# A change to a kernel

A Trainium2 kernel in raw Bass. Each change is traced through the code before it is run; then its result is given, and at the end why.

## The inputs

The reference program's inputs, by name, type and shape:

~~~text
x: float32 [8, 32, 512]
ctx_4096: float32 [8, 512, 512]
L0_xattn_W_lin1: float32 [64, 256]
L0_xattn_b_lin1: float32 [64]
L0_xattn_W_lin2: float32 [64, 256]
L0_xattn_b_lin2: float32 [64]
L0_xattn_W_conv1: float32 [32, 64]
L0_xattn_W_conv2: float32 [64, 64]
L0_xattn_W_conv3: float32 [32, 128]
L0_attn_bv_q: float32 [4, 128]
L0_attn_bv_k: float32 [4, 128]
L0_attn_bv_v: float32 [4, 128]
L0_ffn_w12: float32 [1024, 512]
L0_ffn_b12: float32 [1024]
L0_ffn_w3: float32 [512, 512]
L0_ffn_b3: float32 [512]
~~~

## The kernel

This version passes the check below. Parts that the changes do not touch are left out, as marked.

~~~python
from contextlib import ExitStack
from math import log, sqrt
import numpy as np
import concourse.bass as bass
from concourse import mybir
from concourse.alu_op_type import AluOpType as ALU
ACT = mybir.ActivationFunctionType
AX = mybir.AxisListType
F32 = mybir.dt.float32
F16 = mybir.dt.float16
BF16 = mybir.dt.bfloat16
I32 = mybir.dt.int32
B, C, N = 8, 32, 512
BH = 4
HALVES = B // BH
M = 4
K = 10
HEADS = 4
BITS = 10
NT = N // 128
CMP = 2 * B + BH
EPS = 1e-5
G = 12
ROWS = G * K
SPAN = G + K - 1
COLS = HEADS * SPAN
# ... lines 27 to 29 left out
SW = 528
# ... lines 31 to 33 left out
OUTS = (32, 64)
LAST_ROWS = (N - (STEPS - 1) * G) * K
def constants():
# ... lines 37 to 48 left out
    for _ in range(3):
        part = short(rest)
# ... lines 51 to 69 left out
def build(nc, d):
    ctx = ExitStack()
    with ctx:
# ... lines 73 to 76 left out
        bank = [ctx.enter_context(nc.psum_tensor(f"bank{i}", [128, 512], F32)) for i in range(8)]
        chunk_dram = nc.dram_tensor("chunk_scratch", (4, CMP * N), BF16, kind="Internal").ap()
        split_dram = nc.dram_tensor("split_scratch", (2, 2, B * N), F32, kind="Internal").ap()
# ... lines 80 to 83 left out
        headmask = sb("headmask", [128, HEADS], F32)
        iota = sb("iota", [128, N], F16)
        ident16 = sb("ident16", [128, 128], F16)
# ... lines 87 to 89 left out
        wv_hi = [sb(f"wv_hi{l}", [128, OUTS[l]], F16) for l in range(2)]
        wv_lo = [sb(f"wv_lo{l}", [128, OUTS[l]], F16) for l in range(2)]
        wcen = [sb(f"wcen{l}", [128, BH * OUTS[l]], F32) for l in range(2)]
        wdif = [sb(f"wdif{l}", [128, BH * OUTS[l]], F32) for l in range(2)]
# ... lines 94 to 100 left out
        cen16 = sb("cen16", [128, N], F16)
        cen32 = sb("cen32", [128, N], F32)
        fT = sb("fT", [128, 2, 512], F16)
# ... lines 104 to 107 left out
        ranks = sb("ranks", [128, M * B * NT], F32)
        counts = sb("counts", [128, CMP * NT], F32)
        lst = sb("lst", [128, 6], F32)
        xq = sb("xq", [128, 2, BH * ROWS], F16)
        dif = sb("dif", [128, 2, BH * COLS], F32)
        mx = sb("mx", [128, 2, BH * HEADS], F32)
        ex = sb("ex", [128, 2, BH * COLS], F32)
        sm = sb("sm", [128, 2, BH * HEADS], F32)
        rs = sb("rs", [128, 2, BH * HEADS], F32)
# ... lines 117 to 122 left out
        VW = HEADS * (SW - 3)
        SET = 2 * BH * HEADS * SW + 2 * BH * SW + 2 * BH * NPAD
        AREA = 2 * M * NT * N + 2 * SET + 2 * VW
        arena = sb("arena", [128, AREA], BF16)
        at_, operands = 0, []
        for width in (CMP * N, CMP * N, CMP * 128, CMP * 128):
            operands.append(arena[:, at_:at_ + width])
            at_ += width
        RA, RB, LA, LB = operands
        def carver(v, at):
            def take(count, dt=F32):
                nonlocal at
                n = count * (2 if dt == F32 else 1)
                at += n
# ... lines 137 to 143 stand in the diff
            klo.append(take(BH * HEADS * SW, F16).rearrange("p (b c) -> p b c", b=BH))
            Sx.append(take(BH * SW).rearrange("p (b s) -> p b s", b=BH))
            Frep.append(take(BH * NPAD).rearrange("p (b n) -> p b n", b=BH))
        vT = take(2 * VW, F16).rearrange("p (a c) -> p a c", a=2)
        take = carver(arena, 2 * M * NT * N + SET)
        key_rows = take(4 * 2 * N).rearrange("p (s a n) -> p s a n", s=4, a=2)
        low_dif = take(8 * N).rearrange("p (s n) -> p s n", s=8)
        XK, T1, T2, XH = (take(3 * 64).bitcast(I32).rearrange("p (w a j) -> p w a j", w=3, a=2) for _ in range(4))
        T3 = take(4 * 64).bitcast(I32).rearrange("p (c j) -> p c j", c=4)
        split = take(2 * 64).rearrange("p (c j) -> p c j", c=2)
        xyz, xyz_r, xyz_up = (take(3 * 32).rearrange("p (c j) -> p c j", c=3) for _ in range(3))
        xyz_q = take(3 * 32).bitcast(I32).rearrange("p (c j) -> p c j", c=3)
        to_points = take(3 * 128)[0:3 * B, :]
        wfull, wback = ([take(OUTS[l]) for l in range(2)] for _ in range(2))
        crd = ymax[0:3 * B, 0, 0:N]
        cs = sb("cs", [3 * B, 16], F32)
# ... lines 160 to 162 left out
        split_rows = ex[0:2 * B * NT, :, :].rearrange("p a b -> p (a b)")[:, 0:256].rearrange("p (a n) -> p a n", a=2)
        s_hi = sb("s_hi", [128, SW], F16)
        s_lo = sb("s_lo", [128, SW], F16)
        own = sb("own", [128, 2, 2 * B * NT], F32)
        take = carver(arena, 0)
        w12T = take(4 * 1024).rearrange("p (k m) -> p k m", k=4)
        w3T = take(4 * 512).rearrange("p (k m) -> p k m", k=4)
        bind, sgb = (take(3 * N).rearrange("p (a n) -> p a n", a=3) for _ in range(2))
        b12 = sb("b12", [128, 8], F32)
        F2 = take(2 * N).rearrange("p (a n) -> p a n", a=2)
        tmp = take(2 * N).rearrange("p (a n) -> p a n", a=2)
        b3row, causal = take(N), take(128)
        qkv = take(3 * N).rearrange("p (a n) -> p a n", a=3)
        qkT = take(8 * 128).rearrange("p (a n) -> p a n", a=8)
        sg = take(4 * 128).rearrange("p (a n) -> p a n", a=4)
        sgm = take(4 * 128).rearrange("p (a n) -> p a n", a=4)
        xn = take(2 * N).rearrange("p (a n) -> p a n", a=2)
        xnT = take(4 * 256).rearrange("p (a n) -> p a n", a=4)
        gate = take(4 * 256).rearrange("p (a n) -> p a n", a=4)
        x4T = take(4 * 256).rearrange("p (a n) -> p a n", a=4)
        outb = take(2 * N).rearrange("p (a n) -> p a n", a=2)
        res = take(2 * N).rearrange("p (a n) -> p a n", a=2)
# ... lines 185 to 187 left out
        S = {name: sem(name) for name in (
# ... lines 189 to 193 left out
            "f0_ready f1_ready f2_ready fT_psum fT_hi fT_lo onehot sorted_psum sorted_sb sorted_low key_hi key_lo "
            "cen_done z_psum z_ready vT_psum vT_hi vT_lo "
# ... lines 196 to 201 left out
        def chain(eng, name):
            count = [0]
            def link(ins):
                count[0] += 1
                ins.then_inc(S[name], 1)
                eng.wait_ge(S[name], count[0])
            return link
        PEEL = 6
        def pipeline(eng, p, step, lag, inserts):
            def insert(t):
                for work in inserts.get(t, ()):
                    work()
            for t in range(PEEL):
# ... lines 215 to 230 stand in the diff
            if not isinstance(t, int) or 0 <= t < STEPS:
                stage(p, t, k)
            elif t < 0 < p:
                stage(p - 1, STEPS + t, k)
        def features_ready(eng, u, l):
            eng.wait_ge(S["f0_ready" if l == 0 else "f1_ready"], 1 if l == 0 else u + 1)
        def freed(eng, s, name, lag=2):
            if not isinstance(s, int) or s >= lag:
                eng.wait_ge(S[name], s + 1 - lag)
        def past(eng, q, name, each=1):
            if q >= 2:
                eng.wait_ge(S[name], each * STEPS * (q - 1))
        OWN_AT = 10
        PASSES = [(u, l) for l in range(2) for u in range(HALVES)]
        Z_BEFORE = [0, 1, 2, 4, 6]
# ... lines 246 to 268 stand in the diff
            return bass.AP(v.tensor, v.offset, [v.ap[0]] + step_list)
        def by_head(v):
            return v.rearrange("p (b s h) -> p b h s", b=BH, h=HEADS)
        def heads(v):
# ... lines 273 to 277 left out
        SORT_BANK = (6, 7)
        VAL_BANK, Y_BANK = 4, 5
        @block.sync
        def _(sp):
# ... lines 282 to 285 left out
            for b in range(B):
# ... lines 287 to 292 left out
            for dst, name in ((ident, "c_ident"), (headmask, "c_headmask"), (iota, "c_iota")):
                sp.dma_start(dst[:, :], d[name]).then_inc(S["consts"], 16)
            for l in range(2):
                src = d[f"wc{l}T"]
                sp.dma_start(wconvT[l].rearrange("k (r o) -> k r o", o=OUTS[l]),
                             bass.AP(src.tensor, src.offset, [src.ap[0], [0, 128 // OUTS[l]], src.ap[1]]))\
# ... lines 299 to 301 left out
            def constant_rows(v, rows, row):
                tiles = v.shape[1] == CMP * 128
                reps, words = (CMP, 64) if tiles else (1, v.shape[1] // 2)
                src = d["c_key_rows"][row:row + 1, :]
                for r in rows:
                    sp.dma_start(v[r::32, :].bitcast(I32).rearrange("g (b n) -> g b n", b=reps),
                                 bass.AP(src.tensor, src.offset, [[64 if tiles else 0, NT], [0, reps], [1, words]]))\
# ... lines 309 to 313 left out
            def operands_in(j0, j1, name):
                for i, (R, L, r, l) in enumerate(((RB, LB, 0, 2), (RA, LA, 0, 3), (RA, LA, 1, 4), (RA, LA, 2, 5))):
                    src = chunk_dram[i:i + 1, N * j0:N * j1]
                    sp.dma_start(R[r::32, N * j0:N * j1], bass.AP(src.tensor, src.offset, [[0, NT], src.ap[1]]))\
                        .then_inc(S[name], 16)
                    sp.dma_start(L[l::32, 128 * j0:128 * j1].rearrange("g (j n) -> g j n", n=128),
                                 src[0].rearrange("(j g n) -> g j n", g=NT, n=128)).then_inc(S[name], 16)
            sp.wait_ge(S["chunks_done"], 1)
            for m in range(2):
                sp.dma_start(chunk_dram[:, B * N * m:B * N * (m + 1)].rearrange("c (p j) -> p c j", j=32),
# ... lines 324 to 348 left out
            for p, (u, l) in enumerate(PASSES):
                F = features(u, l)
# ... lines 351 to 374 left out
        def _(pool):
# ... lines 376 to 380 left out
            for b in range(BH):
                o = slice(C * b, C * b + C)
                r = 64 * (b % 2)
                for dst, src in ((w3bd[o, 0, o], d["w3cT"][0:C, :]), (w3bd[o, 1, o], d["w3cT"][C:2 * C, :]),
                                 (w3bd[r:r + 64, 2 + b // 2, o], d["w3cT"][2 * C:4 * C, :])):
                    pool.dma_start(dst, src).then_inc(S["weights"], 16)
# ... lines 387 to 389 left out
            def lower_differences(j):
                i, slot, half = j - BH, j % 4, j % 2
# ... lines 392 to 400 left out
            for k in range(2):
                g.memset(Sx[k][:, :, 0:LEFT], 0.0)
                g.memset(Sx[k][:, :, LEFT + N + 4:SW], 0.0).then_inc(S["zeroed"], 1)
                g.memset(Frep[k][:, :, N:NPAD], 0.0).then_inc(S["zeroed"], 1)
            def form_x(p, t, k):
                s = STEPS * p + t
                sx, fr = Sx[p % 2], Frep[p % 2]
                freed(pool, s, "sc_ready")
                if isinstance(t, int) and t == 0:
                    pool.wait_ge(S[f"frep{p % 2}"], 16 * 16 * (p // 2 + 1))
                    pool.wait_ge(S["sorted_sb"], 3 * BH * (p + 1))
                src = window(sx[:, 0, :], G * t, [[SW, BH], [1, G], [1, K]])
                cen = window(fr[:, 0, :], G * t, [[NPAD, BH], [1, G], [0, K]])
                out = xq[:, k, :].rearrange("p (b n i) -> p b n i", b=BH, n=G)
                ins = g.tensor_tensor(out, src, cen, ALU.subtract)
                if isinstance(t, int) and t == 0:
                    ins.then_inc(S["x_main"], 1)
                    pool.wait_ge(S["x_main"], p + 1)
                    for n in range(LEFT):
                        w = LEFT - n
                        ins = g.tensor_tensor(out[:, :, n, 0:w], window(sx[:, 0, :], n + K, [[SW, BH], [0, w]]),
                                              window(fr[:, 0, :], n, [[NPAD, BH], [0, w]]), ALU.subtract)
# ... lines 423 to 426 left out
            def normalise(p, t, k):
# ... lines 428 to 430 left out
                g.tensor_tensor(by_head(at[0:ROWS, k, :]), by_head(ex[0:ROWS, k, :]),
                                spread(heads(rs[0:ROWS, k, :]), SPAN), ALU.mult).then_inc(S["a_ready"], 1)
            def step(p, t, k):
                if isinstance(t, int) and t + 1 >= STEPS:
                    if t + 1 == STEPS and p + 1 < len(PASSES):
                        form_x(p + 1, 0, 1 - k)
                else:
                    form_x(p, t + 1, 1 - k)
                behind(normalise, p, t - 1, 1 - k)
            form_x(0, 0, 0)
            for p in range(len(PASSES)):
                pipeline(pool, p, step, 1, {})
        @block.scalar
        def _(act):
# ... lines 445 to 451 left out
            act.wait_ge(S["dve_link"], 3)
            act.wait_ge(S["consts"], 16 * 3)
            nc.scalar.copy(ident16[:, :], ident[:, :]).then_inc(S["ident16_ready"], 1)
            def prepare(q, j):
# ... lines 456 to 462 stand in the diff
                        past(act, q, "v_psum")
                    n = 3 * (BH * q + b)
                    nc.scalar.copy(Sx[par][:, b, LEFT:LEFT + N], bank[SORT_BANK[b % 2]][:, :]).then_inc(S["sorted_sb"], 1)
                    act.wait_ge(S["sorted_sb"], n + 1)
                    nc.scalar.copy(Sx[par][:, b, LEFT + N:LEFT + N + 4],
                                   window(Sx[par][:, b, :], LEFT + N - 1, [[0, 4]])).then_inc(S["sorted_sb"], 1)
                    act.wait_ge(S["sorted_sb"], n + 2)
# ... lines 470 to 485 stand in the diff
                    nc.scalar.activation(z[:, par, g, 0:N], bank[7][:, :], ACT.Identity, bias=bias[l][:, 0:1])\
                        .then_inc(S["z_ready"], 1)
                if j == 0:
                    features_ready(act, u, l)
                    if q:
                        act.wait_ge(S["z_psum"], Z_BEFORE[q])
                    nc.scalar.copy(cen16[:, :], features(u, l)).then_inc(S["cen_done"], 1)
                    act.wait_ge(S["cen_done"], 2 * q + 1)
                    nc.scalar.copy(cen32[:, :], cen16[:, :]).then_inc(S["cen_done"], 1)
# ... lines 495 to 511 stand in the diff
                    act.wait_ge(S["v_psum"], STEPS * p)
                nc.scalar.copy(vT[:, 0, VCW * c:VCW * c + VCW], bank[6 + c % 2][:, 0:VCW]).then_inc(S["vT_hi"], 1)
            def gates(u):
                for m in range(4):
# ... lines 516 to 518 left out
            def after(u, j):
                if j in (1, 2, 7):
                    root(1)
                    if u == 1 and j == 2:
                        gates(0)
                elif j == 4:
                    for a in range(2):
                        act.wait_ge(S["att_T"], 2 * u + a + 1)
                        nc.scalar.copy(qkT[:, 4 * a:4 * a + 4, :], four(bank[6 + a][:, :])).then_inc(S["att_Tc"], 1)
                elif j == 5:
                    act.wait_ge(S["att_sc"], u + 1)
                    nc.scalar.activation(sg[:, :, :], four(bank[6][:, :]), ACT.Sigmoid, scale=4.0 * 128 ** -0.5)\
                        .then_inc(S["att_sg"], 1)
                elif j == 9:
                    act.wait_ge(S["ffn_T"], u + 1)
                    nc.scalar.copy(xnT[:, :, 128 * u:128 * u + 128], four(bank[6][:, :])).then_inc(S["ffn_Tc"], 1)
            for l in range(2):
                O = OUTS[l]
                act.wait_ge(S["folded"], 2 * l + 1)
                link(nc.scalar.activation(wfull[l], bank[0][:, 0:O], ACT.Copy, scale=W_SCALE))
                link(nc.scalar.copy(wv_hi[l][:, :], wfull[l]))
                nc.scalar.copy(wback[l], wv_hi[l][:, :]).then_inc(S["fold_taken"], 1)
                act.wait_ge(S["folded"], 2 * l + 2)
                for b in range(BH):
                    r = slice(C * b, C * b + C)
                    nc.scalar.copy(wcen[l][r, O * b:O * b + O], bank[1][r, 0:O])
                    nc.scalar.mul(wdif[l][r, O * b:O * b + O], bank[1][r, 64:64 + O], -1.0)
# ... lines 546 to 552 stand in the diff
                for nt in range(NT):
                    ins = nc.scalar.activation(bank[i4 + nt][:, :], bank[i4 + nt][:, :], ACT.Sign,
                                               accum_out=counts[:, bass.ds(NT * j + nt, 1)])
                ins.then_inc(S["act_counted"], 1)
# ... lines 557 to 563 stand in the diff
                act.wait_ge(S["d_ready"], s + 1)
                freed(act, s, "a_ready")
                nc.scalar.activation(ex[0:ROWS, k, :], dif[0:ROWS, k, :], ACT.Exp, scale=HEAD_SCALE)\
                    .then_inc(S["e_ready"], 1)
            def factors(p, t, k):
# ... lines 569 to 573 left out
                nc.scalar.activation(val[:, k, 0:BH * O], bank[VAL_BANK][0:COLS, 0:BH * O],
                                     ACT.Copy, scale=1.0 / W_SCALE).then_inc(S["v_sb"], 1)
            def step(p, t, k):
                behind(exponentials, p, t, k)
                behind(factors, p, t - 2, k)
            for p in range(len(PASSES)):
                first = {ROOT_AT: [lambda p=p: root(PASSES[p - 1][1] + 1)]} if p else {}
                pipeline(act, p, step, 2, spare_work(p, first, value_columns, prepare, after))
            root(2)
            for j in range(AFTER):
                after(1, j)
            gates(1)
        @block.tensor
        def _(pe):
            def cols(v, start, n):
                return v[:, bass.ds(start, n)]
            def prepare(q, j):
# ... lines 591 to 614 stand in the diff
                        pe.wait_ge(S["sorted_sb"], 3 * BH * q)
                        pe.wait_ge(S["vT_lo"], VC * min(q, 2))
                    for nt in range(NT):
# ... lines 618 to 635 stand in the diff
                    pe.wait_ge(S["sorted_sb"], 3 * BH * (p + 1))
                else:
                    pe.wait_ge(S["vT_lo"], n - 1)
                for i, (w, keys) in enumerate(((wv_hi, khi), (wv_lo, khi), (wv_hi, klo))):
                    for b in range(BH):
                        ins = nc.tensor.matmul(bank[6 + c % 2][C * b:C * b + C, 0:VCW], w[0][:, :],
                                               keys[p % 2][:, b, VCW * c:VCW * c + VCW], start=(i == 0), stop=(i == 2))
# ... lines 643 to 656 left out
            def after(u, j):
                if j == 0:
                    if u == 0:
                        pe.wait_ge(S["weights"], 16 * (3 * BH + 1))
                        pe.wait_ge(S["sorted_sb"], 3 * BH * len(PASSES))
                    else:
                        pe.wait_ge(S["ffn_Tc"], 1)
                    parts = (FX[:, u, :], F1[:, u, :], F2[:, 0, :], F2[:, 1, :])
                    for i, f in enumerate(parts):
                        if i >= 2:
                            pe.wait_ge(S["f2_ready"], 2 * u + i - 1)
                        ins = nc.tensor.matmul(bank[6][:, :], w3bd[:, i, :], f, start=(i == 0), stop=(i == 3))
                    ins.then_inc(S["h3_psum"], 1)
                elif j == 3:
                    pe.wait_ge(S["att_in"], u + 1)
                    for a in range(2):
                        for h in range(4):
                            ins = nc.tensor.transpose(bank[6 + a][:, 128 * h:128 * h + 128],
                                                      qkv[:, a, 128 * h:128 * h + 128], ident[:, :])
                        ins.then_inc(S["att_T"], 1)
                elif j == 4:
                    pe.wait_ge(S["att_Tc"], 2 * u + 2)
                    for h in range(4):
                        ins = nc.tensor.matmul(bank[6][:, 128 * h:128 * h + 128], qkT[:, 4 + h, :], qkT[:, h, :],
                                               start=True, stop=True)
                    ins.then_inc(S["att_sc"], 1)
                    if u == 1:
                        ffn_out(0, 0)
                        ffn_out(0, 1)
                elif j == 6:
                    pe.wait_ge(S["att_m"], u + 1)
                    for h in range(4):
                        ins = nc.tensor.matmul(bank[7][:, 128 * h:128 * h + 128], sgm[:, h, :],
                                               qkv[:, 2, 128 * h:128 * h + 128], start=True, stop=True)
                    ins.then_inc(S["att_o"], 1)
                    if u == 1:
                        ffn_out(0, 2)
                        ffn_out(0, 3)
                elif j == 8:
                    pe.wait_ge(S["ffn_x"], u + 1)
                    for c in range(4):
                        ins = nc.tensor.transpose(bank[6][:, 128 * c:128 * c + 128], xn[:, u, 128 * c:128 * c + 128],
                                                  ident[:, :])
                    ins.then_inc(S["ffn_T"], 1)
# ... lines 701 to 707 left out
            for l in range(2):
# ... lines 709 to 711 left out
                for m in range(M):
                    slot = PERMS[l].index(m)
                    ins = nc.tensor.matmul(bank[0][C * m:C * m + C, 0:O], wlin[l][:, 4 * C + slot:8 * C:4],
                                           wconvT[l][:, 0:O], start=True, stop=True)
                ins.then_inc(S["folded"], 1)
                for b in range(BH):
                    for kind in range(2):
                        for slot in range(M):
                            nc.tensor.matmul(bank[1][C * b:C * b + C, 64 * kind:64 * kind + O],
                                             wlin[l][:, 4 * C * kind + slot:4 * C * (kind + 1):4],
                                             wconvT[l][:, 0:O], start=(slot == 0), stop=(slot == M - 1))
                nc.tensor.matmul(bank[1][:, 128:129], wconvT[l], blin[l][:, :], start=True, stop=True)\
# ... lines 724 to 731 stand in the diff
                    for nt in range(NT):
                        g = slice(32 * nt, 32 * nt + rows)
                        ins = nc.tensor.matmul(bank[4 * (j % 2) + nt][:, :], L[g, 128 * j:128 * j + 128],
                                               R[g, N * j:N * j + N], start=(part == 0), stop=(part == 1))
                ins.then_inc(S["cmp_ready"], 1)
            pe.wait_ge(S["chunk_in"], 16 * 8)
            pe.wait_ge(S["key_rows_in"], 16 * 12)
            pe.wait_ge(S["z_ready"], 1)
            for j in range(OWN_AT):
                compare(j)
            pe.wait_ge(S["act_counted"], OWN_AT - 1)
            pe.wait_ge(S["split_in"], 16)
            for a in range(2):
                ins = nc.tensor.transpose(bank[0][:, 64 * a:64 * a + 64], split_rows[:, a, :], ident[0:64, 0:64])
            ins.then_inc(S["own_psum"], 1)
            pe.wait_ge(S["own_ready"], 1)
            for j in range(OWN_AT, CMP):
                if j == 2 * B:
                    pe.wait_ge(S["chunk_h_in"], 16 * 8)
                compare(j)
# ... lines 752 to 758 stand in the diff
                edge = isinstance(t, int) and t == 0
                freed(pe, s, "d_ready")
                sc = bank[k][0:ROWS, 0:BH * COLS]
                rows = 3 * G if edge else G
                msk = (edge_mask if edge else inner_mask)[:, :]
                msk = bass.AP(msk.tensor, msk.offset, [msk.ap[0], [0, BH], [1, SPAN], [0, HEADS]])
                nc.tensor.matmul(sc, rows_ind[0:rows, :], msk, start=True, stop=False, skip_group_check=True)
                if edge:
                    pe.wait_ge(S["key_hi"], BH * (p + 1))
                    pe.wait_ge(S["key_lo"], BH * (p + 1))
                pe.wait_ge(S["x_ready"], s + 1)
                for b in range(BH):
                    for keys in (khi[par], klo[par]):
                        ins = nc.tensor.matmul(sc[:, COLS * b:COLS * b + COLS], xq[:, k, ROWS * b:ROWS * b + ROWS],
                                               cols(keys[:, b, :], HEADS * G * t, COLS), start=False,
# ... lines 774 to 783 left out
            def values(p, t, k):
                l, par = PASSES[p][1], p % 2
                s, O = STEPS * p + t, OUTS[l]
                freed(pe, s, "v_sb", 1)
                o = bank[VAL_BANK][0:COLS, 0:BH * O]
                if l == 0:
                    if isinstance(t, int) and t < VC:
                        pe.wait_ge(S["vT_lo"], VC * p + t + 1)
                    for a in range(2):
                        ins = nc.tensor.matmul(o, cols(vT[:, a, :], HEADS * G * t, COLS), ident16[:, :],
                                               start=(a == 0), stop=(a == 1))
                else:
                    for b in range(BH):
                        hi, lo = (cols(keys[:, b, :], HEADS * G * t, COLS) for keys in (khi[par], klo[par]))
                        for i, (w, keys) in enumerate(((wv_hi, hi), (wv_lo, hi), (wv_hi, lo))):
                            ins = nc.tensor.matmul(o[:, O * b:O * b + O], keys, w[l][:, :],
                                                   start=(i == 0), stop=(i == 2))
                ins.then_inc(S["v_psum"], 1)
            def products(p, t, k):
# ... lines 803 to 807 left out
                for b in range(BH):
                    r, c = (C * b, 0) if l == 0 else (64 * (b % 2), ROWS * (b // 2))
# ... lines 810 to 813 left out
            def step(p, t, k):
                behind(scores, p, t, k)
                behind(turn, p, t - 2, k)
                behind(values, p, t - 2, k)
                behind(products, p, t - 3, 1 - k)
# ... lines 819 to 840 left out
        def _(dve):
# ... lines 842 to 882 left out
            dve.wait_ge(S["points_in"], 16 * B)
# ... lines 884 to 933 left out
            for l in range(2):
                dve.wait_ge(S["fold_taken"], 2 * l + 1)
                v.tensor_tensor(wv_lo[l][:, :], wfull[l], wback[l], ALU.subtract).then_inc(S["folded_low"], 1)
            def fT_low(q):
                v.tensor_tensor(fT[:, 1, :], bank[6][:, :], fT[:, 0, :], ALU.subtract).then_inc(S["fT_lo"], 1)
# ... lines 939 to 958 left out
            for sh, src, dst in ((1, t1, t2), (2, t2, t3), (4, t3, t1), (8, t1, t2)):
                link(v.scalar_tensor_tensor(dst, src, sh, src, SHR, XOR))
# ... lines 961 to 967 left out
            v.tensor_scalar(split[:, 0, :], T3[:, 0, :], float(2 ** 15), None, ALU.mult)
# ... lines 969 to 974 left out
            for j in range(BH, 2 * B):
                i, slot, half = j - BH, j % 4, j % 2
                dve.wait_ge(S[f"rows_in{slot}"], 16 * (i // 4) + 16)
                for nt in range(NT):
                    dve.wait_ge(S["low_ready"], NT * i + nt + 1)
                    c, r = NT * j + nt, 2 * B * NT + NT * j + nt
                    ins = v.scalar_tensor_tensor(low_dif[:, 4 * half + nt, :], key_rows[:, slot, 0, :],
                                                 own[:, 0, c:c + 1], low_dif[:, 4 * half + nt, :],
                                                 ALU.subtract, ALU.is_lt, accum_out=ranks[:, r:r + 1])
                ins.then_inc(S["dve_counted"], 1)
            dve.wait_ge(S["act_counted"], CMP)
            dve.wait_ge(S["dve_counted"], 2 * B - BH)
            v.tensor_scalar(ranks[:, 0:CMP * NT], counts[:, :], -0.5, 0.5 * (N - 1), ALU.mult, ALU.add)\
                .then_inc(S["ranked"], 1)
            dve.wait_ge(S["ranked"], 1)
# ... lines 990 to 1022 stand in the diff
                v.tensor_tensor(vT[:, 1, w], bank[6 + c % 2][:, 0:VCW], vT[:, 0, w], ALU.subtract)\
                    .then_inc(S["vT_lo"], 1)
            def finish(p):
                u, l = PASSES[p]
                inverse_root(l + 1)
                for g in range(l + 1):
                    y = ymax_of(p)[:, g, 0:N]
                    link(v.tensor_scalar(y, y, mv[:, g, 0:1], rstd[:, g:g + 1],
                                         ALU.subtract, ALU.mult))
                    dst = F1[:, u, :] if l == 0 else F2[:, g, :]
                    v.scalar_tensor_tensor(dst, y, 0.2, y, ALU.mult, ALU.max)\
                        .then_inc(S["f1_ready" if l == 0 else "f2_ready"], 1)
            def stats(src):
                link(v.bn_stats(lst[:, :], src))
                to_root(v.bn_aggr(mv[:, 0, :], lst[:, :]))
            def gated(u):
                w = slice(128 * u, 128 * u + 128)
                for m in range(4):
                    dve.wait_ge(S["ffn_g"], 4 * u + m + 1)
                    v.scalar_tensor_tensor(x4T[:, m, w], bank[m][:, 128:256], b12[:, 4 + m:5 + m], gate[:, m, w],
                                           ALU.add, ALU.mult).then_inc(S["ffn_x4"], 1)
# ... lines 1044 to 1046 left out
            def after(u, j):
                x = X[:, u, :]
                if j == 0 and u == 0:
                    dve.wait_ge(S["bind_in"], 16 * 5)
                    wb, sgn = (a.rearrange("p a (h e) -> p (a h) e", h=4) for a in (bind, sgb))
                    link(v.tensor_reduce(alpha[:, :], wb, AX.X, ALU.add, apply_absolute_value=True))
                    link(v.tensor_scalar(alpha[:, :], alpha[:, :], 1.0 / 128, None, ALU.mult))
                    link(v.tensor_scalar(sgn, wb, 0.0, 2.0, ALU.is_ge, ALU.mult))
                    link(v.tensor_scalar(sgn, sgn, -1.0, None, ALU.add))
                    link(v.tensor_tensor(sgn, sgn, spread(alpha[:, :], 128), ALU.mult))
                    link(v.tensor_tensor(sgn, sgn, wb, ALU.subtract))
                    link(v.tensor_tensor(wb, sgn, wb, ALU.add))
                elif j == 1:
                    dve.wait_ge(S["h3_psum"], u + 1)
                    stats(bank[6][:, :])
                elif j == 2:
                    inverse_root(1)
                    link(v.tensor_scalar(tmp[:, 0, :], bank[6][:, :], mv[:, 0, 0:1], rstd[:, 0:1], ALU.subtract, ALU.mult))
                    link(v.scalar_tensor_tensor(tmp[:, 1, :], tmp[:, 0, :], 0.2, tmp[:, 0, :], ALU.mult, ALU.max))
                    link(v.tensor_tensor(x, x, tmp[:, 1, :], ALU.add))
                    stats(x)
                elif j == 3:
                    inverse_root(1)
                    link(v.tensor_scalar(xn[:, u, :], x, mv[:, 0, 0:1], rstd[:, 0:1], ALU.subtract, ALU.mult))
                    for a in range(3):
                        ins = v.tensor_tensor(qkv[:, a, :], xn[:, u, :], bind[:, a, :], ALU.mult)
                    ins.then_inc(S["att_in"], 1)
                    if u == 1:
                        gated(0)
                elif j == 5:
                    dve.wait_ge(S["att_sg"], u + 1)
                    v.tensor_tensor(sgm[:, :, :], sg[:, :, :], window(causal, 0, [[0, 4], [1, 128]]), ALU.mult)\
                        .then_inc(S["att_m"], 1)
                elif j == 7:
                    dve.wait_ge(S["att_o"], u + 1)
                    link(v.tensor_tensor(x, bank[7][:, :], x, ALU.add))
                    stats(x)
                elif j == 8:
                    inverse_root(1)
                    v.tensor_scalar(xn[:, u, :], x, mv[:, 0, 0:1], rstd[:, 0:1], ALU.subtract, ALU.mult)\
                        .then_inc(S["ffn_x"], 1)
                    v.tensor_tensor(res[:, u, :], x, b3row, ALU.add).then_inc(S["x_updated"], 1)
                    if u == 1:
                        dve.wait_ge(S["x_updated"], 2)
                        ffn_store(0)
            for j in range(PREP):
                prepare(0, j)
            def softmax_in(p, t, k):
# ... lines 1095 to 1100 left out
                v.tensor_tensor(by_head(dif[0:ROWS, k, :]), sc,
                                spread(heads(mx[0:ROWS, k, :]), SPAN), ALU.subtract).then_inc(S["d_ready"], 1)
# ... lines 1103 to 1110 left out
            def outputs(p, t, k):
                l, par = PASSES[p][1], p % 2
                s, w = STEPS * p + t, ROWS * (l + 1)
                dve.wait_ge(S["y_psum"], s + 1)
                if isinstance(t, int) and t == 0:
                    dve.wait_ge(S["z_ready"], Z_BEFORE[p + 1])
# ... lines 1117 to 1119 left out
                v.tensor_tensor(by_point(ys[:, k, 0:w]), by_point(bank[Y_BANK][:, 0:w]),
                                window(z[:, par, 0, :], G * t, [[NPAD, l + 1], [1, G], [0, K]]), ALU.add)\
# ... lines 1122 to 1133 left out
                dve.wait_ge(S["var_ready"], variances[0])
            def step(p, t, k):
                behind(outputs, p, t - 4, k)
                behind(softmax_sum, p, t - 1, 1 - k)
# ... lines 1138 to 1144 stand in the diff
                after(1, j)
            gated(1)
            ffn_store(1)
def kernel(**inputs):
# ... lines 1149 to 1166 left out
    d["out"] = nc.dram_tensor("out", (B, C, N), F32, kind="ExternalOutput").ap()
# ... lines 1168 to 1170 left out
~~~

## The check

Each version is built for the chip and then run in the instruction-level simulator with its race detector on. The run must end, and the outputs must be finite and agree with the reference within bounds. A version can fail by a data race, a semaphore race, a deadlock, NaN or inf, wrong values, a read of memory that it has not written, or a refusal by the build. The simulator fills memory that was never written with NaN and refuses most reads of bytes that still belong to an earlier tile.

## Change 1, to the kernel above

~~~diff
--- before.py
+++ after.py
@@ -137,7 +137,7 @@
                 return v[:, at - n:at].bitcast(dt)
             return take
         take = carver(arena, 0)
-        perm = take(2 * M * NT * N, F16).rearrange("p (s j r) -> p s j r", s=4, r=N)
+        perm = take(2 * M * NT * N, F16).rearrange("p (s m r) -> p s m r", s=8, r=N)
         khi, klo, Sx, Frep = [], [], [], []
         for _ in range(2):
             khi.append(take(BH * HEADS * SW, F16).rearrange("p (b c) -> p b c", b=BH))
@@ -215,16 +215,18 @@
                 step(p, t, (p + t) % 2)
                 insert(t)
             end = STEPS - 1
-            cuts = [PEEL] + [t + 1 for t in sorted(inserts) if PEEL <= t < end - 1] + [end]
-            for lo, hi in zip(cuts, cuts[1:]):
-                if hi - lo == 2:
-                    step(p, lo, p % 2)
-                    step(p, lo + 1, 1 - p % 2)
-                else:
-                    with eng.Fori(lo // 2, hi // 2) as i:
+            busy = [i for i in range(PEEL // 2, end // 2) if 2 * i in inserts or 2 * i + 1 in inserts]
+            lo = PEEL // 2
+            for pair in busy + [end // 2]:
+                if lo < pair:
+                    with eng.Fori(lo, pair) as i:
                         step(p, 2 * i, p % 2)
                         step(p, 2 * i + 1, 1 - p % 2)
-                insert(hi - 1)
+                if pair < end // 2:
+                    for t in (2 * pair, 2 * pair + 1):
+                        step(p, t, (p + t) % 2)
+                        insert(t)
+                lo = pair + 1
             for t in range(end, STEPS + (lag if p == len(PASSES) - 1 else 0)):
                 step(p, t, (p + t) % 2)
         def behind(stage, p, t, k):
@@ -246,23 +248,23 @@
         ROOT_AT, FINISH_AT = 4, 5
         VC = 5
         VCW = VW // VC
-        PREP = 12
+        PREP = 24
         AFTER = 10
         def features(u, l):
             return FX[:, u, :] if l == 0 else F1[:, u, :]
         def ymax_of(p):
             return (ymax[:, 0:1], ymax[:, 1:2], ymax[:, 2:4], ymax[:, 0:2])[p]
-        def spare_work(p, first, values, prepare, after):
+        def spare_work(p, first, values, prepare, after, behind_by=0):
             plan = {t: list(work) for t, work in first.items()}
             if PASSES[p][1] == 0:
                 for c in range(VC):
-                    plan.setdefault(c, []).append(lambda c=c: values(p, c))
+                    plan.setdefault(c + behind_by, []).append(lambda c=c: values(p, c))
             if p + 1 < len(PASSES):
                 for j in range(PREP):
-                    plan[7 + 2 * j] = [lambda j=j: prepare(p + 1, j)]
+                    plan.setdefault(7 + j, []).append(lambda j=j: prepare(p + 1, j))
             else:
                 for j in range(AFTER):
-                    plan[7 + 2 * j] = [lambda j=j: after(0, j)]
+                    plan.setdefault(7 + 2 * j, []).append(lambda j=j: after(0, j))
             return plan
         def window(base, n0, step_list):
             v = base[:, bass.ds(n0, 1)]
@@ -456,7 +458,7 @@
                 u, l = PASSES[q]
                 par = q % 2
                 def sorted_out(b):
-                    act.wait_ge(S["sorted_psum"], 2 * (BH * q + b + 1))
+                    act.wait_ge(S["sorted_psum"], NT * (BH * q + b + 1))
                     if b == 0:
                         act.wait_ge(S["zeroed"], 5)
                         past(act, q, "x_ready")
@@ -470,16 +472,14 @@
                     if q or b:
                         act.wait_ge(S["sorted_low"], BH * q + b)
                     nc.scalar.copy(s_hi[:, :], Sx[par][:, b, :]).then_inc(S["sorted_sb"], 1)
-                    for h in range(HEADS):
-                        ins = nc.scalar.activation(khi[par][:, b, h::HEADS], Sx[par][:, b, :], ACT.Copy,
-                                                   scale=headmask[:, h:h + 1])
-                    ins.then_inc(S["key_hi"], 1)
-                def keys_low(b):
+                def by_heads(keys, src, b, h0, name):
+                    for h in (h0, h0 + 1):
+                        ins = nc.scalar.activation(keys[par][:, b, h::HEADS], src, ACT.Copy, scale=headmask[:, h:h + 1])
+                    if h0:
+                        ins.then_inc(S[name], 1)
+                def keys_low(b, h0):
                     act.wait_ge(S["sorted_low"], BH * q + b + 1)
-                    for h in range(HEADS):
-                        ins = nc.scalar.activation(klo[par][:, b, h::HEADS], s_lo[:, :], ACT.Copy,
-                                                   scale=headmask[:, h:h + 1])
-                    ins.then_inc(S["key_lo"], 1)
+                    by_heads(klo, s_lo[:, :], b, h0, "key_lo")
                 def z_out(g):
                     act.wait_ge(S["z_psum"], Z_BEFORE[q] + g + 1)
                     past(act, q, "ys_done")
@@ -495,17 +495,22 @@
                 elif j == 1:
                     act.wait_ge(S["fT_psum"], q + 1)
                     if q:
-                        act.wait_ge(S["sorted_psum"], 2 * BH * q)
+                        act.wait_ge(S["sorted_psum"], NT * BH * q)
                     nc.scalar.copy(fT[:, 0, :], bank[6][:, :]).then_inc(S["fT_hi"], 1)
-                elif j == 2:
+                elif j == 3:
                     z_out(0)
-                elif j == 3 and l == 1:
+                elif j == 6 and l == 1:
                     z_out(1)
-                elif 4 <= j < 4 + 2 * BH:
-                    if j % 2 == 0:
-                        sorted_out(j // 2 - 2)
-                    elif q or j // 2 < 4:
-                        keys_low(j // 2 - 2)
+                for b in range(BH):
+                    at_ = j - 7 - NT * b
+                    if at_ in (3, 4) and (q or b < 2):
+                        keys_low(b, 2 * (at_ - 3))
+                for b in range(BH):
+                    at_ = j - 7 - NT * b
+                    if at_ == 0:
+                        sorted_out(b)
+                    elif at_ in (1, 2):
+                        by_heads(khi, Sx[par][:, b, :], b, 2 * (at_ - 1), "key_hi")
             def value_columns(p, c):
                 act.wait_ge(S["vT_psum"], VC * p + c + 1)
                 if p:
@@ -546,7 +551,7 @@
                 nc.scalar.copy(bias[l][:, :], bank[1][:, 128:129]).then_inc(S["fold_taken"], 1)
                 if l == 0:
                     root(2)
-            for j in range(3):
+            for j in range(4):
                 prepare(0, j)
             def count(j, i4):
                 act.wait_ge(S["cmp_ready"], j + 1)
@@ -557,7 +562,7 @@
             with act.Fori(0, CMP // 2) as i:
                 count(2 * i, 0)
                 count(2 * i + 1, 4)
-            for j in range(3, PREP):
+            for j in range(4, PREP):
                 prepare(0, j)
             def exponentials(p, t, k):
                 s = STEPS * p + t
@@ -591,24 +596,24 @@
                 u, l = PASSES[q]
                 par = q % 2
                 F = features(u, l)
-                def sort(b, half):
-                    n = 2 * (BH * q + b) + half
+                def sort(b, nt):
+                    n = NT * (BH * q + b) + nt
                     pe.wait_ge(S["onehot"], n + 1)
-                    if b >= 2 and half == 0:
+                    if b >= 2 and nt == 0:
                         pe.wait_ge(S["sorted_sb"], 3 * (BH * q + b - 2) + 1)
-                    for i in range(2):
-                        nt = 2 * half + i
-                        for part in range(2):
-                            for m in range(M):
-                                ins = nc.tensor.matmul(bank[SORT_BANK[b % 2]][C * m:C * m + C, :],
-                                                       fT[:, part, 128 * nt + C * b:128 * nt + C * b + C],
-                                                       perm[:, n % 4, 2 * m + i, :],
-                                                       start=(nt == 0 and part == 0), stop=(nt == NT - 1 and part == 1))
+                    for part in range(2):
+                        for m in range(M):
+                            ins = nc.tensor.matmul(bank[SORT_BANK[b % 2]][C * m:C * m + C, :],
+                                                   fT[:, part, 128 * nt + C * b:128 * nt + C * b + C],
+                                                   perm[:, n % 8, m, :],
+                                                   start=(nt == 0 and part == 0), stop=(nt == NT - 1 and part == 1))
                     ins.then_inc(S["sorted_psum"], 1)
-                def centre(g):
+                def centre(g, part):
                     w = slice(128 * g, 128 * g + 128)
-                    nc.tensor.matmul(bank[7][:, :], wcen[l][:, w], cen32[:, :], start=True, stop=False)
-                    nc.tensor.matmul(bank[7][:, :], wdif[l][:, w], F, start=False, stop=True).then_inc(S["z_psum"], 1)
+                    if part == 0:
+                        nc.tensor.matmul(bank[7][:, :], wcen[l][:, w], cen32[:, :], start=True, stop=False)
+                    else:
+                        nc.tensor.matmul(bank[7][:, :], wdif[l][:, w], F, start=False, stop=True).then_inc(S["z_psum"], 1)
                 if j == 0:
                     features_ready(pe, u, l)
                     if q:
@@ -618,18 +623,19 @@
                         ins = nc.tensor.transpose(bank[6][:, 128 * nt:128 * nt + 128], F[:, 128 * nt:128 * nt + 128],
                                                   ident[:, :])
                     ins.then_inc(S["fT_psum"], 1)
-                elif j == 1:
+                elif j in (1, 2):
                     pe.wait_ge(S["cen_done"], 2 * q + 2)
-                    centre(0)
+                    centre(0, j - 1)
+                elif j in (4, 5) and l == 1:
+                    pe.wait_ge(S["z_ready"], Z_BEFORE[q] + 1)
+                    centre(1, j - 4)
+                if j == 3:
                     pe.wait_ge(S["fT_lo"], q + 1)
                     pe.wait_ge(S["fT_hi"], q + 1)
-                elif 2 <= j < 2 + 2 * BH:
-                    if j == 4:
+                if 3 <= j < 3 + NT * BH:
+                    if j == 3 + NT:
                         pe.wait_ge(S["z_ready"], Z_BEFORE[q + 1])
-                    sort((j - 2) // 2, j % 2)
-                    if j == 2 and l == 1:
-                        pe.wait_ge(S["z_ready"], Z_BEFORE[q] + 1)
-                        centre(1)
+                    sort((j - 3) // NT, (j - 3) % NT)
             def value_columns(p, c):
                 n = VC * p + c
                 if c < 2:
@@ -724,8 +730,8 @@
                     .then_inc(S["folded"], 1)
             pe.wait_ge(S["fold_taken"], 4)
             pe.wait_ge(S["consts"], 16 * 3)
-            prepare(0, 0)
-            prepare(0, 1)
+            for j in range(3):
+                prepare(0, j)
             def compare(j):
                 freed(pe, j, "act_counted")
                 for part, (L, R, rows) in enumerate(((LA, RA, 6), (LB, RB, 4))):
@@ -752,7 +758,7 @@
             pe.wait_ge(S["act_counted"], CMP)
             pe.wait_ge(S["masks"], 16 * 3)
             pe.wait_ge(S["ident16_ready"], 1)
-            for j in range(2, PREP):
+            for j in range(3, PREP):
                 prepare(0, j)
             def scores(p, t, k):
                 s, par = STEPS * p + t, p % 2
@@ -990,33 +996,32 @@
             def prepare(q, j):
                 u, l = PASSES[q]
                 par = q % 2
-                def one_hot(b, half):
-                    n = 2 * (BH * q + b) + half
-                    if n >= 4:
-                        dve.wait_ge(S["sorted_psum"], n - 3)
+                if j < NT * BH:
+                    b, nt = j // NT, j % NT
+                    n = NT * BH * q + j
+                    if n >= 8:
+                        dve.wait_ge(S["sorted_psum"], n - 7)
                     for m in range(M):
-                        for i in range(2):
-                            r = (m * B + BH * u + b) * NT + 2 * half + i
-                            ins = v.tensor_scalar(perm[:, n % 4, 2 * m + i, :], iota[:, :],
-                                                  ranks[:, r:r + 1], None, ALU.is_equal)
+                        r = (m * B + BH * u + b) * NT + nt
+                        ins = v.tensor_scalar(perm[:, n % 8, m, :], iota[:, :], ranks[:, r:r + 1], None, ALU.is_equal)
                     ins.then_inc(S["onehot"], 1)
-                if j < 2 * BH:
-                    one_hot(j // 2, j % 2)
-                if j == 1 and q:
+                if j == 2 and q:
                     dve.wait_ge(S["fT_hi"], q + 1)
                     fT_low(q)
-                elif 4 <= j < 4 + 2 * BH and j % 2 == 0:
-                    b = j // 2 - 2
-                    dve.wait_ge(S["sorted_sb"], 3 * (BH * q + b + 1))
-                    if q or b:
-                        dve.wait_ge(S["key_lo"], BH * q + b)
-                    v.tensor_tensor(s_lo[:, :], Sx[par][:, b, :], s_hi[:, :], ALU.subtract).then_inc(S["sorted_low"], 1)
-                if 4 <= j < 4 + 2 * BH and j % 2 and q == 0 and j // 2 >= 4:
-                    b = j // 2 - 2
-                    dve.wait_ge(S["sorted_low"], b + 1)
-                    for h in range(HEADS):
-                        ins = v.tensor_scalar(klo[par][:, b, h::HEADS], s_lo[:, :], headmask[:, h:h + 1], None, ALU.mult)
-                    ins.then_inc(S["key_lo"], 1)
+                for b in range(BH):
+                    at_ = j - 8 - NT * b
+                    if at_ == 0:
+                        dve.wait_ge(S["sorted_sb"], 3 * (BH * q + b + 1))
+                        if q or b:
+                            dve.wait_ge(S["key_lo"], BH * q + b)
+                        v.tensor_tensor(s_lo[:, :], Sx[par][:, b, :], s_hi[:, :], ALU.subtract)\
+                            .then_inc(S["sorted_low"], 1)
+                    elif at_ == 1 and q == 0 and b >= 2:
+                        dve.wait_ge(S["sorted_low"], b + 1)
+                        for h in range(HEADS):
+                            ins = v.tensor_scalar(klo[par][:, b, h::HEADS], s_lo[:, :], headmask[:, h:h + 1], None,
+                                                  ALU.mult)
+                        ins.then_inc(S["key_lo"], 1)
             def value_columns(p, c):
                 w = slice(VCW * c, VCW * c + VCW)
                 dve.wait_ge(S["vT_hi"], VC * p + c + 1)
@@ -1138,7 +1143,7 @@
                 behind(softmax_in, p, t, k)
             for p in range(len(PASSES)):
                 first = {3: [lambda p=p: variance(p - 1)], FINISH_AT: [lambda p=p: finish(p - 1)]} if p else {}
-                pipeline(dve, p, step, 4, spare_work(p, first, value_columns, prepare, after))
+                pipeline(dve, p, step, 4, spare_work(p, first, value_columns, prepare, after, 1))
             variance(len(PASSES) - 1)
             finish(len(PASSES) - 1)
             for j in range(AFTER):
~~~

### Trace

1. The hunks, in order.
 - `perm`: viewed as 8 slots of M=4 rows instead of 4 slots of 8.
 - `pipeline`: busy step pairs are unrolled, and the rest stay in `Fori`.
 - `PREP` becomes 24, inserts move to t = 7+j, and DVE value columns move one step later (`behind_by`=1).
 - ACT `prepare`: `sorted_psum` now counts by NT, `khi`/`klo` work is split in halves, z_out moves to j=3 and 6.
 - ACT preamble: `range(3)` becomes `range(4)`.
 - PE `prepare`: sort per nt, centre in two parts, and the fT waits move from j=1 to j=3. Banks 6 and 7.
 - PE preamble: j=0..2 run before compare, and 3..23 after.
 - DVE `prepare`: one_hot per nt, fT_low at j=2, `s_lo` at 8+4b, own klo at 9+4b.

2. `perm` size. `take(2 * M * NT * N, F16)` is 2·4·4·512 = 16384 elements, and 8·4·512 = 16384. The offsets after it are unchanged.

3. Pipeline coverage. N=512 and G=12 give STEPS=43 and end=42. With inserts at 7..30, `busy` is pairs 3..15. Steps 6..31 are unrolled, `Fori(16, 21)` covers 32..41, and step 42 follows. For Pool `inserts` is empty, so `Fori(3, 21)` covers 6..41. In the last pass, inserts 7,9,..,25 make pairs 3,4,..,12 busy. Each step runs once, with k = (p+t)%2 in both forms. Inserts at t<6 run in the PEEL loop, so no insert is dropped.

4. Value columns. Does the DVE delay starve PE? `values` for t<5 waits `vT_lo` at VC*p+t+1 and runs in PE step t+2. DVE adds that count in its insert at t+1. To get there DVE needs scores up to t+1, which PE has already issued, and outputs t-3, whose products were issued in PE step t. PE's `value_columns(4)` waits for `n - 1`, meaning c=0..2, which DVE provides at t=3. At t=5 DVE runs finish first, which needs ACT's root at t=4. ACT reaches that after factors(2), needing `vT_lo` for c=2. No cycle arises.

5. Slots of perm. DVE writes slot n%8 after `sorted_psum` ≥ n-7, so sort n-8 is complete. For q=0, n=8 needs sort 0, which PE runs at j=3 after onehot 1 and fT_lo. At n=15, sort 7 is needed, with onehot 8 already given. For q=1, n=16 needs sort 8 of the previous round. This holds.

6. Sort banks in later passes. Sort b=0 uses bank 6 for j=3..6, after `fT_lo` and `fT_hi` ≥ q+1. Sort b=1 starts at j=7 on bank 7 after `z_ready` ≥ Z_BEFORE[q+1]. For l=1, centre(1) at j=4,5 also uses bank 7, after `z_ready` ≥ Z_BEFORE[q]+1. ACT reads it at j=6. Sort b=0 and centre(1), open at once, lie in different banks, so neither `start` clears the other's bits; the Trainium skill's PSUM page limits a first-matmul clear to its own bank and quadrants. Sort b=2 waits `sorted_sb` ≥ 3(BH·q)+1, the copy out of bank 6.

7. Keys. ACT sorted_out(b) runs at j=7+4b, after PE finishes at j=6+4b with NT(BH·q+b+1) increments. khi halves run at 8+4b and 9+4b, klo halves at 10+4b and 11+4b. DVE's `s_lo` at 8+4b waits `key_lo` ≥ BH·q+b, for b ≥ 1 reached by ACT at j=7+4b with the second klo half of b-1, except that for q=0 and b=3 the last increment is DVE's own. ACT waits `sorted_low` ≥ BH·q+b before rewriting `s_hi`. At the end, b=3 gives j=22 and 23, within PREP=24. For q=0, DVE makes klo for b=2 at j=17 and b=3 at j=21. It waited `key_lo` ≥ 2 before its first own increment, so the mixed incrementers are ordered.

8. The moved fT waits in the preamble. The old `elif j == 1` held `pe.wait_ge(S["fT_lo"], q + 1)` and the fT_hi wait. Both stood in `prepare(0, 1)`, before compare. Now they are under `if j == 3`, and for q=0 that runs in `for j in range(3, PREP)`, after all 20 compares. What did they protect there? `prepare(0, 0)` transposes F into bank 6. ACT copies bank 6 to `fT[:, 0, :]`, and DVE's `fT_low(0)` reads `bank[6][:, :]`. Then `compare(1)` writes `bank[4 * (j % 2) + nt]`, which is bank 6 at nt=2, with start=True.

9. What still orders compare(1) after those reads? `freed(pe, j, "act_counted")` does nothing for j<2. The remaining waits are `cen_done` ≥ 2, which ACT raises at j=0, `chunk_in`, `key_rows_in` and `z_ready` ≥ 1. `z_ready` 1 comes from ACT at j=3, behind the fT_hi copy on the same FIFO queue, so ACT's read is covered. It says nothing about DVE: ACT j=0..3 waits on no fT_lo. `key_rows_in` follows DMAs of constant rows. `fold_taken` is ACT's.

10. Could `chunk_in` cover DVE? SP waits `chunks_done` before storing the chunks. If DVE raised that after fT_low(0), its read would be ordered. The increment and the call are both in lines left out, so this is not certain. The printed layout leans the other way: `fT_low` is defined after the `wv_lo` loop, so the call comes later, while points_in and a 50-line block precede that loop. The XOR loop and `split` later serve the keys gathered in `own`. No printed line makes the chunks depend on fT_low.

11. Consequence. The Trainium skill's PSUM page says a TensorE write and a VectorE read of one bank and quadrant need a semaphore, and that a collision raises an error and corrupts the read. With the wait gone, compare(1)'s write to bank 6 has no printed edge from fT_low(0)'s read. After OWN_AT the `own_ready` wait would order DVE, but compare(1) to compare(9) are already issued.

12. Weighing. Slots, counts and the in-pass schedule close. The preamble loses its only printed wait between DVE's bank 6 read and the compare matmuls. A hidden chunk dependence could close it, but nothing shown does. A race on bank 6 is the forecast, with no deadlock or wrong count expected before it.

Verdict before the run: it fails with a data race (chance of passing: 25 in 100).

### Result

The version failed with a data race.

~~~text
PsumBankConflict: PSUM bank conflict (core 0): PE WRITE(bank6) and the earlier DVE READ(bank6) both use PSUM bank 6, partitions 0-31, and nothing orders them: the earlier instruction is DVE instruction #71 and engine PE is only synchronized with DVE instructions through #68.
Prior Instruction I-8724 : DVE TensorTensor wait:S[fT_hi]>=1 out=[dt.float16@fT_set+512:[[1024, 128], [1, 512]]] in=[dt.float32@bank6_set:[[512, 128], [1, 512]], dt.float16@fT_set:[[1024, 128], [1, 512]]] op=AluOpType.subtract  update:S[fT_lo]++1
Current Instruction I-2483 :  PE Matmult out=[dt.float32@bank6_set:[[512, 128], [1, 512]]] in=[dt.bfloat16@arena_set+4549632:[[71080, 6], [1, 512]], dt.bfloat16@arena_set+4569728:[[71080, 6], [1, 128]]] start_tensor_calc=True stop_tensor_calc=False tile_size=(32, 128) tile_position=(64, 0) 
~~~

## Trying a fix

Steps 8, 9 and 11 found this fault. PE's unordered WRITE(bank6) is the first-part compare matmul; DVE instruction #71, updating fT_lo, is `fT_low(0)`, while PE knows DVE only through #68. Needed before compare(1): a PE wait for fT_lo at 1, which also covers ACT's copy through fT_hi.

~~~diff
--- before.py
+++ after.py
@@ -733,4 +733,5 @@
             for j in range(3):
                 prepare(0, j)
+            pe.wait_ge(S["fT_lo"], 1)
             def compare(j):
                 freed(pe, j, "act_counted")
~~~

The wait stands after the transposes and both centre parts and before every compare, so bank 6 is free when compare(1) writes it. The kernel before the change waited for the same count at this point, and DVE's subtract needs only fT_hi after the transposes, so a deadlock is unlikely. Later rounds keep their wait at j=3. The remaining risk is a second fault in the finer in-pass schedule, which the early stop may have hidden; its printed counts close. Chance of passing: 84 in 100.

The patched version passed the check.

The run confirms that `pe.wait_ge(S["fT_lo"], 1)` orders the pair and that no second fault hid behind the early stop in the simulator; the patched version was not run on a chip. It cures the fault. Standing before `compare(0)`, which uses banks 0 to 3, it also holds that compare back from overlapping `fT_low(0)`; a wait before `compare(1)` would do. All of the change's finer steps are kept.

## Why change 1 failed

Before the change, `prepare(0, 1)` ran `pe.wait_ge(S["fT_lo"], q + 1)` ahead of the compares, and that wait protected the features in the bank. The rule comes from the Trainium skill's PSUM page: TensorE and VectorE must not touch one bank and quadrant at the same time, or `PSUM_COLLISION` follows with wrong reads. Even without overlap, a compare that lands first would replace the features with comparison data. A chip is therefore exposed; how often the timing would hit it was not measured.

The trace in hindsight. Steps 8 and 9 decided it, and both hold: the moved `fT_lo` wait, bank 4+2=6 for `compare(1)`, and no other printed edge to DVE. Recounted: CMP=20, perm 16384 elements, busy pairs 3 to 15, klo at j=22 and 23 for b=3. Step 10 rested on left-out lines and guessed from the layout that the chunks do not wait for `fT_low`; the message settles this, since it finds nothing that orders the pair. Step 9's claim that ACT's read is covered rests on the queue's FIFO order; the message does not test it, and the patched version's wait covers that read as well. The trace named no second fault, and the patched version's pass agrees with its closed suspicions about slots and key counts in the simulator.

To carry over. When a pipelined preparation is cut into more steps, check which waits a partly run preamble used to execute, and whether the code after it reuses memory, such as a PSUM bank, that such a wait protected.
